# A change to a kernel

A Trainium2 kernel in raw Bass. Each change is traced through the code before it is run; then its result is given, and at the end why.

## The inputs

From the reference program:

~~~python
kernel_name = 'mk_audio_tower_d1_tok_audfeat4096_r4_a85da6'
~~~

The reference program's inputs, by name, type and shape:

~~~text
x: float32 [32, 750, 320]
L0_tok_w1: float32 [1024, 2560]
L0_tok_w2: float32 [1024, 512]
L0_tok_ln_pre_w: float32 [2560]
L0_tok_ln_post_w: float32 [1024]
L0_attn_wq_a: float32 [256, 1024]
L0_attn_q_a_ln_w: float32 [256]
L0_attn_wq_b: float32 [4096, 256]
L0_attn_wkv_a: float32 [128, 1024]
L0_attn_kv_a_ln_w: float32 [64]
L0_attn_wkv_b: float32 [6144, 64]
L0_attn_wo: float32 [1024, 4096]
L0_ffn_base_W: float32 [1024, 1024]
L0_ffn_base_b: float32 [1024]
L0_ffn_router_W: float32 [15, 1024]
L0_ffn_router_b: float32 [15]
L0_ffn_A: float32 [8, 16, 1024]
L0_ffn_B: float32 [8, 1024, 16]
L0_ffn_expert_map: int32 [15]
~~~

## The kernel

This version passes the check below. Parts that the changes do not touch are left out, as marked.

~~~python
import math
from contextlib import ExitStack
import numpy as np
import concourse.bass as bass
from concourse import mybir
F32 = mybir.dt.float32
F32R = mybir.dt.float32r
BF16 = mybir.dt.bfloat16
I32 = mybir.dt.int32
ALU = mybir.AluOpType
ACT = mybir.ActivationFunctionType
AX = mybir.AxisListType
P = 128
BATCH, SEQ = 32, 94
TOK = BATCH * SEQ
TILES = -(-TOK // P)
TOKP = TILES * P
DIN = 2560
KIN = DIN // P
HID = 512
DM = 1024
KM = DM // P
QR, KR, RO = 256, 64, 64
# ... lines 24 to 26 left out
GROUPS, GB = 8, 4
# ... lines 28 to 30 left out
RMS_EPS, LN_EPS = 1e-6, 1e-5
SCALE = float((NOPE + RO) ** -0.5 * (0.1 * math.log(128.0) + 1.0) ** 2)
# ... lines 33 to 36 left out
def stage(k, m, d, unroll, n):
    place = (m - d) % unroll
    body = k + (m - d - place) // unroll
    item = body * unroll + place
    if isinstance(k, int) and not 0 <= item < n:
        return None
    return item, place, body
def first(item, n):
    return isinstance(item, int) and item < n
def run_steps(eng, n, depth, unroll, body, last=0):
# ... lines 47 to 60 left out
        self.eng, self.sem, self.per_step = eng, sem, per_step
# ... lines 62 to 87 left out
class Memory:
# ... lines 89 to 91 left out
    def sb(self, name, shape, dt=F32):
        return self.ctx.enter_context(self.nc.sbuf_tensor(f"{self.name}_{name}", shape, dt))
    def ps(self, name, shape, dt=F32):
        return self.ctx.enter_context(self.nc.psum_tensor(f"{self.name}_{name}", shape, dt))
    def sem(self, name):
        return self.ctx.enter_context(self.nc.semaphore(f"{self.name}_{name}"))
    def stored(self, name, n):
        return [Memory.whole.enter_context(self.nc.semaphore(f"{self.name}_{name}{i}")) for i in range(n)]
    def sems(self, name, n):
        return [self.sem(f"{name}{i}") for i in range(n)]
class Splitter:
    RING = 4
# ... lines 104 to 106 left out
        mem = Memory(nc, Memory.whole, "split")
# ... lines 108 to 112 left out
    def pieces(self, raw, sources):
        part = WeightPieces()
        part.of, part.raw, part.sources = self, raw, sources
        part.before, part.loads, part.ring = self.done, list(self.loads), len(raw)
        self.done += len(sources)
        assert part.before % self.RING == 0
        for n in range(len(sources)):
            self.loads[n % len(raw)] += 16
        return part
class WeightPieces:
    def into(self, parts):
        self.parts = parts
    def load(self, sp, n):
        split = self.before + n - self.ring + 1
# ... lines 127 to 146 left out
    def wait(self, eng, n):
        eng.wait_ge(self.of.lo_done, self.before + n + 1)
def three_pass(nc, outs, xhi, xlo, his, los, start, stop, onto=False):
    for x, ws, a, b in ((xlo, his, start, False), (xhi, los, False, False), (xhi, his, False, stop)):
        for o, w in zip(outs, ws):
            last = nc.tensor.matmul(o, x, w, start=a, stop=b, skip_group_check=onto)
    return last
def tok_up(nc, d, split, ident):
    with ExitStack() as ctx:
        mem = Memory(nc, ctx, "up")
        w_hi = mem.sb("w_hi", [P, KIN, 2 * HID], F32R)
        w_lo = mem.sb("w_lo", [P, KIN, 2 * HID], F32R)
        CW = KCH * P
# ... lines 160 to 163 left out
        junk = mem.sb("junk", [P, CW], BF16)
# ... lines 165 to 178 left out
        raw_in = mem.sems("raw_in", NCH)
        xs_in = mem.sems("xs_in", 2)
# ... lines 181 to 189 left out
        gt_stored = mem.sems("gt_stored", 2)
        link_sem = mem.sem("link")
# ... lines 192 to 196 left out
        def _(sp):
            def body(k, m):
                s = stage(k, m, 0, 2, TILES)
                if s is not None:
                    load(s[0])
                s = stage(k, m, 1, 2, TILES)
                if s is not None:
                    t, b, _ = s
                    sp.wait_ge(gt_done, t + 1)
                    sp.dma_start(d["g_t"][t], gt[b][:]).then_inc(gt_stored[b], 16)
            def load(t):
                for c in range(NCH):
# ... lines 209 to 211 left out
                    if first(t, 1) and c == 0:
                        sp.dma_start(fac[:], d["pre_ln"]).then_inc(fac_in, 16)
                        sp.dma_start(ident[:], d["ident"]).then_inc(ident_in, 16)
# ... lines 215 to 224 left out
        def _(act):
            act.wait_ge(fac_in, 16)
            def body(k, m):
                s = stage(k, m, 0, 2, TILES)
                if s is not None:
                    t, b, _ = s
                    for c in range(NCH):
# ... lines 232 to 234 left out
                        nc.scalar.activation(x_hi[c][:], raw[c][:], ACT.Copy).then_inc(hi_done, 1)
# ... lines 236 to 246 left out
                if s is not None:
# ... lines 248 to 252 left out
                    nc.scalar.activation(sil[b][:], ps_h[b][:, HID:2 * HID], ACT.Silu,
                                         scale=r[b][:, 0:1]).then_inc(sil_done, 1)
# ... lines 255 to 257 left out
                    nc.scalar.activation(gt[b][:], ps_t[b][:], ACT.Copy).then_inc(gt_done, 1)
            run_steps(act, TILES, DEPTH, 2, body)
        @block.vector
        def _(dve):
            link = Link(dve, link_sem, INV_SQRT_LINKS + 2)
            dve.wait_ge(fac_in, 16)
            def body(k, m):
                s = stage(k, m, 0, 2, TILES)
                if s is not None:
                    t, b, _ = s
                    link.step(t)
                    for c in range(NCH):
                        dve.wait_ge(hi_done, 4 * t + c + 1)
                        nc.vector.tensor_tensor(x_lo[c][:], raw[c][:], x_hi[c][:], ALU.subtract).then_inc(lo_done, 1)
# ... lines 272 to 275 left out
                if s1 is not None:
                    t, b, _ = s1
                    dve.wait_ge(sil_done, t + 1)
                    nc.vector.scalar_tensor_tensor(g[b][:], ps_h[b][:, 0:HID], r[b][:, 0:1], sil[b][:],
                                                   ALU.mult, ALU.mult).then_inc(g_done, 1)
# ... lines 281 to 290 left out
        def _(pe):
            pe.wait_ge(ident_in, 16)
            def body(k, m):
                s = stage(k, m, 0, 2, TILES)
                s1 = stage(k, m, 1, 2, TILES)
                for c in range(NCH):
                    if s is not None:
# ... lines 298 to 301 left out
                        outs = [ps_h[b][:, 0:HID], ps_h[b][:, HID:2 * HID]]
                        for j in range(KCH):
                            n = KCH * c + j
                            if first(t, 1):
                                w1.wait(pe, 2 * n + 1)
                            last = three_pass(nc, outs, x_hi[c][:, j, :], x_lo[c][:, j, :],
# ... lines 308 to 310 left out
                    if c == 0 and s1 is not None:
# ... lines 312 to 315 left out
                        for j in range(HID // P):
                            last = nc.tensor.transpose(ps_t[b][:, P * j:P * j + P], g[b][:, P * j:P * j + P], ident[:])
                        last.then_inc(t_done, 1)
            run_steps(pe, TILES, DEPTH, 2, body)
def tok_down(nc, d, split, ring, ident, qn_hi, qn_lo, k_t):
    W = QR + KR + RO
    with ExitStack() as ctx:
# ... lines 323 to 335 stand in the diff
        root = [mem.sb(f"root{i}", [P, 4]) for i in range(2)]
        vec = [mem.sb(f"vec{i}", [P, 16]) for i in range(2)]
# ... lines 338 to 346 stand in the diff
        by_cos = mem.sb("by_cos", [P, RO])
        by_sin = mem.sb("by_sin", [P, RO])
        wqn = [mem.sb(f"wqn{i}", [P, QR]) for i in range(2)]
        wk = [mem.sb(f"wk{i}", [P, KR]) for i in range(2)]
        wqp = [mem.sb(f"wqp{i}", [P, 2, P]) for i in range(2)]
        wv = [mem.sb(f"wv{i}", [P, 2, KR]) for i in range(2)]
        wo = [[ring[2 * i + h][:, 0:DM] for h in range(2)] for i in range(2)]
# ... lines 354 to 365 stand in the diff
        eps = mem.sb("eps", [P, 1])
        eps_set = mem.sem("eps_set")
        const_in = mem.sem("const_in")
        g_in = mem.sems("g_in", 2)
        ghi_done = mem.sem("ghi_done")
        glo_done = mem.sem("glo_done")
        y_made = mem.sem("y_made")
        ysq_done = mem.sem("ysq_done")
        yroot_done = mem.sem("yroot_done")
        z_done = mem.sem("z_done")
        r_done = mem.sem("r_done")
# ... lines 377 to 386 stand in the diff
        avar_done = mem.sem("avar_done")
        qk_done = mem.sem("qk_done")
        turns_in = mem.sems("turns_in", 2)
# ... lines 390 to 395 left out
        fold_in = mem.sems("fold_in", 2)
# ... lines 397 to 399 left out
        rope_out = mem.sem("rope_out")
        wq_stored = mem.stored("wq_stored", 2)
# ... lines 402 to 408 stand in the diff
        FOLD = {0: 0, 1: 1, 3: 2, 4: 3}
        assert PAIRS == TILES // U * len(FOLD)
# ... lines 411 to 419 left out
        def _(sp):
            def body(k, m):
                s = stage(k, m, 0, U, TILES)
                if s is not None:
                    t, u, kb = s
                    if not first(t, 2):
                        sp.wait_ge(glo_done, t - 1)
                    sp.dma_start(g_raw[u % 2][:], d["g_t"][t].rearrange("p (j c) -> p j c", j=4)).then_inc(g_in[u % 2], 16)
# ... lines 428 to 436 stand in the diff
                    if not first(t, 2):
                        sp.wait_ge(key_done, t - 1)
                    sp.dma_start(turns[u % 2][:], d["turns"][t]).then_inc(turns_in[u % 2], 16)
                s = fold(k, m)
                if s is not None:
# ... lines 442 to 444 left out
                    for dst, name in ((wqn, "wq_nope"), (wk, "wk"), (wqp, "wq_rope"), (wv, "wv")):
                        sp.dma_start(dst[b][:], d[name][p]).then_inc(fold_in[b], 16)
                    if first(p, 1):
                        ws.wait(sp, NW - 1)
                    for h in range(2):
                        sp.dma_start(wo[b][h], d["wo"][p][:, h, :]).then_inc(fold_in[b], 16)
            run_steps(sp, TILES, DEPTH, U, body)
# ... lines 452 to 458 stand in the diff
                    p, b, turn = s
                    pool.wait_ge(fold_in[b], 96 * turn + 96)
                    if not first(p, 2):
                        pool.wait_ge(wq_stored[b], 16 * turn)
                    nc.gpsimd.tensor_tensor(wq_out[b][:, :, P:2 * P], wqp[b][:], qln[:].unsqueeze(2).broadcast_to((P, 2, P)),
                                            ALU.mult).then_inc(rope_out, 1)
                s1 = stage(k, m, D_Y, U, TILES)
# ... lines 466 to 475 left out
                if s is not None:
# ... lines 477 to 483 left out
                    pool.wait_ge(qk_done, t + 1)
# ... lines 485 to 488 left out
                    for one in range(2):
                        out, x, sines = pairs[0][:, :, one], pairs[1][:, :, 1 - one], pairs[2][:, :, one]
                        last = nc.gpsimd.tensor_tensor(out, x, sines, ALU.mult)
# ... lines 492 to 495 left out
                    nc.gpsimd.tensor_tensor(qk[b][:, QR + KR:W], by_cos[:], by_sin[:], ALU.add).then_inc(key_done, 1)
# ... lines 497 to 502 left out
            for b in range(2):
                pool.wait_ge(y_stored[b], 16 * TILES // 2)
                pool.wait_ge(wq_stored[b], 16 * PAIRS // 2)
# ... lines 506 to 512 stand in the diff
                if n == 0 and not first(p, 2):
# ... lines 514 to 543 stand in the diff
                        last = nc.scalar.activation(wq_out[b][:, c, 0:P], ps_f[:, P * c:P * c + P], ACT.Copy,
                                                    scale=qln[:, c:c + 1])
                    last.then_inc(f_out, 1)
                s = stage(k, m, D_Y, U, TILES)
                if s is not None:
                    t, u, kb = s
                    b = u % 2
                    act.wait_ge(y_made, t + 1)
# ... lines 552 to 560 stand in the diff
                if f is not None:
                    fold_half(f, 0)
                if s is not None:
# ... lines 564 to 566 left out
                    nc.scalar.activation(y[b][:], z[:], ACT.Copy, scale=vec[b][:, 1:2]).then_inc(y_done, 1)
                    act.wait_ge(yvar_done, t + 1)
                    nc.scalar.activation(root[b][:, 3:4], vec[b][:, 6:7], ACT.Sqrt).then_inc(yvroot_done, 1)
                s = stage(k, m, D_A, U, TILES)
# ... lines 571 to 576 stand in the diff
                    if not first(t, 1):
                        act.wait_ge(asq_done, 2 * t)
                    nc.scalar.activation(junk_a[:, 0:QR], ps_a[b][:, 0:QR], ACT.Square, scale=QR ** -0.5,
                                         accum_out=ms[b][:, 1:2]).then_inc(asq_done, 1)
# ... lines 581 to 587 stand in the diff
                if s is not None:
                    t, u, kb = s
                    act.wait_ge(qk_turned, t + 1)
                    cols = bass.ts(t, P)
                    nc.scalar.activation(qn_hi[:, :, cols], ps_d[:, 0:2 * P].rearrange("p (c n) -> p c n", c=2),
                                         ACT.Copy).then_inc(qhi_done, 1)
                    nc.scalar.activation(k_t[:, cols], ps_d[:, 2 * P:3 * P], ACT.Copy).then_inc(qhi_done, 1)
            run_steps(act, TILES, DEPTH, U, body)
# ... lines 596 to 618 stand in the diff
                    b = u % 2
                    v = vec[b]
# ... lines 621 to 630 stand in the diff
                    dve.wait_ge(yroot_done, t + 1)
                    if not first(t, 2):
                        dve.wait_ge(yvroot_done, t - 1)
                    nc.vector.tensor_scalar(v[:, 0:1], ms[b][:, 0:1], RMS_EPS, -0.5, ALU.add, ALU.mult)
                    link(nc.vector.reciprocal(v[:, 1:2], root[b][:, 0:1]))
# ... lines 636 to 639 left out
                    link(nc.vector.scalar_tensor_tensor(v[:, 3:4], v[:, 1:2], v[:, 1:2], v[:, 5:6], ALU.mult, ALU.mult))
                    nc.vector.tensor_scalar(v[:, 6:7], v[:, 3:4], LN_EPS, None, ALU.add).then_inc(yvar_done, 1)
                    dve.wait_ge(yvroot_done, t + 1)
# ... lines 643 to 672 stand in the diff
                    cols = bass.ts(t, P)
                    dve.wait_ge(qhi_done, 2 * t + 2)
                    nc.vector.tensor_tensor(qn_lo[:, :, cols], ps_d[:, 0:2 * P].rearrange("p (c n) -> p c n", c=2),
                                            qn_hi[:, :, cols], ALU.subtract).then_inc(qlo_done, 1)
# ... lines 677 to 682 left out
        def _(pe):
# ... lines 684 to 697 left out
            def fold_v(f, n):
                p, b, turn = f
                pe.wait_ge(f_out, 3 * p + 1 + n)
                for h in range(2):
# ... lines 702 to 720 stand in the diff
                s = stage(k, m, D_Y, U, TILES)
# ... lines 722 to 737 stand in the diff
                if late:
                    fold_q(f, 0)
                if late or (s is None and f is not None):
                    fold_q(f, 1)
                if f is not None:
                    fold_v(f, 0)
# ... lines 744 to 758 stand in the diff
                s = stage(k, m, D_Q, U, TILES)
                if s is not None:
                    t, u, kb = s
                    pe.wait_ge(qk_done, t + 1)
# ... lines 763 to 766 left out
                    for j in range(3):
                        last = nc.tensor.transpose(ps_d[:, P * j:P * j + P], qk[u % 2][:, P * j:P * j + P], ident[:])
                    last.then_inc(qk_turned, 1)
            run_steps(pe, TILES, DEPTH, U, body)
def attention(nc, d, wvo, ident, qn_hi, qn_lo, k_t):
    with ExitStack() as ctx:
        mem = Memory(nc, ctx, "attn")
# ... lines 774 to 788 left out
        bias = [mem.sb(f"bias{i}", [P, 8]) for i in range(2)]
# ... lines 790 to 802 left out
        w_in = mem.sems("w_in", 2)
# ... lines 804 to 823 left out
        o_stored = mem.sems("o_stored", 2)
# ... lines 825 to 832 left out
        U = 2 * GROUPS
# ... lines 834 to 843 left out
        def _(sp):
            sp.dma_start(w_raw[0][:], d["wq_pair"][0]).then_inc(w_in[0], 16)
            for dst, name in ((sin, "sin"), (cos, "cos"), (mask, "mask")):
                sp.dma_start(dst[:], d[name]).then_inc(table_in, 16)
            for n in range(Splitter.RING):
                wvo.load(sp, n)
            def body(k, m):
                s = stage(k, m // GROUPS, -1, 2, PAIRS) if m % GROUPS == 0 else None
                if s is not None:
                    p, w, kb = s
                    if not first(p, 2):
                        sp.wait_ge(w_lo_done, 2 * p - 2)
                    sp.dma_start(w_raw[w][:], d["wq_pair"][p]).then_inc(w_in[w], 16)
                s = stage(k, m, D_O, U, N)
                if s is not None:
                    j, u, kb = s
                    g = u % GROUPS
                    sp.wait_ge(o_done, j + 1)
                    sp.dma_start(d["o_t"][:, 2 * kb + u // GROUPS, GT * g:GT * g + GT],
                                 o_t[u % 2][:]).then_inc(o_stored[u % 2], 16)
# ... lines 864 to 867 left out
        def _(pe):
# ... lines 869 to 873 left out
            def body(k, m):
                s = stage(k, m, 0, U, N)
                if s is not None:
# ... lines 877 to 881 left out
                    for ps, at, sem, free in ((ps_r, P, rope_made, swap_done), (ps_l, 0, latent_made, latent_done)):
# ... lines 883 to 935 left out
        def _(act):
# ... lines 937 to 945 left out
            def body(k, m):
# ... lines 947 to 972 left out
                if s is not None:
                    j, u, kb = s
                    act.wait_ge(bias_done, j + 1)
                    for h in range(2):
                        for b in range(GB):
                            n = GB * h + b
                            part = slice(SEQ * b, SEQ * b + SEQ)
                            last = nc.scalar.activation(prob[u % NPR][0:SEQ, h, part], prob[u % NPR][0:SEQ, h, part], ACT.Exp,
                                                        bias=bias[u % 2][0:SEQ, n:n + 1], scale=SCALE,
# ... lines 982 to 987 left out
        def _(dve):
# ... lines 989 to 992 left out
            def split(w, p, c):
# ... lines 994 to 1065 left out
            def body(k, m):
                s = stage(k, m, 0, U, N)
                if s is not None:
                    j, u, kb = s
                    pool.wait_ge(swap_done, j + 1)
                    if not first(j, 1):
                        pool.wait_ge(rope_b_done, j)
                    nc.gpsimd.tensor_tensor(by_sin[:], swapped[:], sin[:], ALU.mult).then_inc(sin_done, 1)
                    pool.wait_ge(sin_done, j + 1)
                    if not first(j, 2):
                        pool.wait_ge(scored, j - 1)
                    nc.gpsimd.tensor_tensor(q_a[u % 2][64:P, :], by_cos[64:P, :], by_sin[64:P, :],
                                            ALU.add).then_inc(rope_a_done, 1)
                s = stage(k, m, D_N, U, N)
                if s is not None:
                    j, u, kb = s
                    pool.wait_ge(share_done, j + 1)
                    pool.wait_ge(rope_a_done, min(j + D_N + 1, N) if isinstance(j, int) else j + D_N + 1)
                    p4 = prob[u % NPR][0:SEQ, :, :].rearrange("p h (b k) -> p (h b) k", b=GB)
                    nc.gpsimd.tensor_tensor(p4, p4, share[u % 2][0:SEQ, :].unsqueeze(2).broadcast_to((SEQ, 8, SEQ)),
                                            ALU.mult).then_inc(prob_done, 1)
            run_steps(pool, N, DEPTH, U, body)
            pool.wait_ge(pad_stored, 16)
def attn_out(nc, d, wvo, wf, h_next, h_next_in):
    CH = 4
    NC = PAIRS // CH
    with ExitStack() as ctx:
        mem = Memory(nc, ctx, "out")
# ... lines 1094 to 1113 left out
            def body(k, m):
                s = stage(k, m, 0, 2, TILES)
                if s is not None:
                    load(s)
                s = stage(k, m, 1, 2, TILES)
                if s is not None:
                    t, b, kb = s
                    sp.wait_ge(h_done, t + 1)
                    sp.dma_start(d["h"][t], h[b][:]).then_inc(h_stored[b], 16)
# ... lines 1123 to 1144 left out
            def body(k, m):
                s = stage(k, m, 0, 2, TILES)
                if s is None:
                    return
                t, b, kb = s
                for c in range(NC):
                    act.wait_ge(raw_in[c], 16 * t + 16)
                    if not first(t, 1):
                        act.wait_ge(x_used, NC * t + (c - NC + 1))
                    nc.scalar.activation(x_hi[c][:], raw[c][:], ACT.Copy).then_inc(hi_done, 1)
                    if first(t, 1):
                        for n in range(CH * c, CH * c + CH):
                            wvo.split_hi(act, n)
# ... lines 1158 to 1160 left out
            def body(k, m):
                s = stage(k, m, 0, 2, TILES)
                if s is not None:
                    t, b, kb = s
                    for c in range(NC):
                        dve.wait_ge(hi_done, NC * t + c + 1)
                        nc.vector.tensor_tensor(x_lo[c][:], raw[c][:], x_hi[c][:], ALU.subtract).then_inc(lo_done, 1)
                        if first(t, 1):
                            for n in range(CH * c, CH * c + CH):
                                wvo.split_lo(dve, n)
                s = stage(k, m, 1, 2, TILES)
                if s is not None:
                    t, b, kb = s
                    dve.wait_ge(x_used, NC * t + NC)
                    dve.wait_ge(y_in[b], 16 * kb + 16)
                    if not first(t, 2):
                        dve.wait_ge(h_stored[b], 16 * kb)
                    nc.vector.tensor_tensor(h[b][:], ps_h[b][:], y[b][:], ALU.add).then_inc(h_done, 1)
            run_steps(dve, TILES, DEPTH, 2, body)
        @block.tensor
        def _(pe):
            def body(k, m):
                s = stage(k, m, 0, 2, TILES)
                if s is None:
                    return
                t, b, kb = s
                outs = [ps_h[b][:, 0:512], ps_h[b][:, 512:1024]]
                if not first(t, 2):
                    pe.wait_ge(h_done, t - 1)
                for c in range(NC):
                    pe.wait_ge(lo_done, NC * t + c + 1)
                    for j in range(CH):
                        n = CH * c + j
                        if first(t, 1):
                            wvo.wait(pe, n)
                        last = three_pass(nc, outs, x_hi[c][:, j, :], x_lo[c][:, j, :],
                                          [w_hi[:, n, 0:512], w_hi[:, n, 512:1024]],
                                          [w_lo[:, n, 0:512], w_lo[:, n, 512:1024]], n == 0, n == PAIRS - 1)
                    last.then_inc(x_used, 1)
            run_steps(pe, TILES, DEPTH, 2, body)
ER = EXP * RANK
FW = DM + ER + NR + 1
# ... lines 1203 to 1205 left out
def ffn(nc, d, wf, h, h_in, ident):
    with ExitStack() as ctx:
        mem = Memory(nc, ctx, "ffn")
# ... lines 1209 to 1214 left out
        bias = mem.sb("bias", [P, DM])
# ... lines 1216 to 1223 left out
        xn = [mem.sb(f"xn{i}", [P, DM]) for i in range(2)]
        xt_hi = [mem.sb(f"xt_hi{i}", [P, KM, P], F32R) for i in range(2)]
        xt_lo = [mem.sb(f"xt_lo{i}", [P, KM, P], F32R) for i in range(2)]
# ... lines 1227 to 1241 left out
        ps_x = [mem.ps(f"ps_x{i}", [P, 4, P]) for i in range(2)]
        const_in = mem.sem("const_in")
        bias_in = mem.sem("bias_in")
        xn_done = mem.sem("xn_done")
        x_turned = mem.sem("x_turned")
        xhi_done = mem.sem("xhi_done")
        xlo_done = mem.sem("xlo_done")
# ... lines 1249 to 1259 left out
        link_sem = mem.sem("link")
        table_sem = mem.sem("table")
        block = ctx.enter_context(nc.Block())
        D_X, D_M, D_L = 1, 2, 3
        DEPTH = 4
        U = 6
# ... lines 1266 to 1269 left out
            def body(k, m):
                s = stage(k, m, D_L + 1, U, TILES)
                if s is not None:
                    t, u, kb = s
                    sp.wait_ge(o_done, t + 1)
                    sp.dma_start(d["out"][t], o[u % 2][:]).then_inc(o_stored[u % 2], 16)
                s = stage(k, m, 0, U, TILES)
                if s is None:
                    return
                t, u, kb = s
                if not first(t, 3):
                    sp.wait_ge(res_done, t - 2)
                    sp.wait_ge(xn_done, t - 2)
                    sp.dma_start(h[u % 3][:], d["h"][t]).then_inc(h_in[u % 3], 16)
                if first(t, 1):
                    sp.dma_start(bias[:], d["base_b"]).then_inc(bias_in, 16)
                if isinstance(t, int) and t == 1:
                    for n in range(EARLY, KM + 1):
                        wf.load(sp, n)
                    for dst, name in ((rbias, "router_b"), (lower, "lower"), (numbers, "numbers"), (emap, "emap")):
                        sp.dma_start(dst[:], d[name]).then_inc(const_in, 16)
# ... lines 1291 to 1296 left out
            def body(k, m):
                s = stage(k, m, 0, U, TILES)
                if s is not None:
                    t, u, kb = s
                    pool.wait_ge(h_in[u % 3], 16 * nth(kb, u, 3))
                    if not first(t, 3):
                        pool.wait_ge(o_done, t - 2)
                    nc.gpsimd.tensor_tensor(res[u % 3][:], h[u % 3][:], bias[:], ALU.add).then_inc(res_done, 1)
# ... lines 1305 to 1337 left out
        def _(dve):
            link = Link(dve, link_sem, INV_SQRT_LINKS + 4 + 11)
            table_link = Link(dve, table_sem, 0)
            def body(k, m):
                s = stage(k, m, D_L, U, TILES)
                if s is not None:
                    t, u, kb = s
                    ps = ps_o[u % 2][2]
# ... lines 1346 to 1385 left out
                if s is not None:
# ... lines 1387 to 1395 left out
                    if not first(t, 2):
                        dve.wait_ge(x_turned, 2 * t - 2)
                    nc.vector.tensor_scalar(xn[u % 2][:], hh[:], vec[:, 8:9], vec[:, 11:12], ALU.subtract,
                                            ALU.mult).then_inc(xn_done, 1)
# ... lines 1400 to 1406 left out
                if s is not None:
                    t, u, kb = s
                    dve.wait_ge(hhi_done, t + 1)
                    nc.vector.tensor_tensor(ht_lo[:], ps_x[0][:, 0, :], ht_hi[:], ALU.subtract).then_inc(hlo_done, 1)
# ... lines 1411 to 1425 left out
        def _(pe):
            def base(s, blocks):
                t, u, kb = s
                for n in blocks:
                    if n % 4 == 0:
                        pe.wait_ge(xlo_done, 2 * t + n // 4 + 1)
                    if first(t, 1):
                        wf.wait(pe, n)
# ... lines 1434 to 1439 left out
            def turn(s):
                t, u, kb = s
                pe.wait_ge(xn_done, t + 1)
                if not first(t, D_L - D_X + 1):
                    pe.wait_ge(hlo_done, t - (D_L - D_X))
                for c in range(2):
                    if not first(t, 1):
                        pe.wait_ge(xlo_done, 2 * t + (c - 1))
# ... lines 1448 to 1450 left out
                    last.then_inc(x_turned, 1)
            def body(k, m):
# ... lines 1453 to 1463 left out
                if sl is not None:
                    t, u, kb = sl
                    pe.wait_ge(hw_done, t + 1)
                    pe.wait_ge(xlo_done, min(2 * t + 2 * (D_L - D_X) + 1, 2 * TILES) if isinstance(t, int)
                               else 2 * t + 2 * (D_L - D_X) + 1)
                    nc.tensor.transpose(ps_x[0][:, 0, :], hw[:], ident[:]).then_inc(hw_turned, 1)
                if s is not None:
                    base(s, range(4, 7))
                if sl is not None:
                    t, u, kb = sl
                    pe.wait_ge(hlo_done, t + 1)
                    if first(t, 1):
                        wf.wait(pe, KM)
# ... lines 1477 to 1484 left out
def build(nc, d):
    with ExitStack() as ctx:
        Memory.whole = ctx
        mem = Memory(nc, ctx, "all")
        ident = mem.sb("ident", [P, P])
        split = Splitter(nc)
        tok_up(nc, d, split, ident)
        shared = Memory(nc, ctx, "shared")
        ring = [shared.sb(f"ring{i}", [P, FW]) for i in range(split.RING)]
        with ExitStack() as kept:
# ... lines 1495 to 1497 left out
            k_t = mem.sb("k_t", [P, TOKP])
# ... lines 1499 to 1503 left out
        h_in = shared.sems("h_in", 3)
        attn_out(nc, d, wvo, wf, h, h_in)
        ffn(nc, d, wf, h, h_in, ident)
def rope_tables():
# ... lines 1508 to 1520 left out
    return (np.ascontiguousarray(np.tile(cos, (1, GB)), dtype=np.float32),
            np.ascontiguousarray(np.tile(sin, (1, GB)), dtype=np.float32))
def blocks(w):
    return w.reshape(-1, P, w.shape[1]).transpose(1, 0, 2)
def kernel(x, L0_tok_w1, L0_tok_w2, L0_tok_ln_pre_w, L0_tok_ln_post_w, L0_attn_wq_a, L0_attn_q_a_ln_w,
# ... lines 1526 to 1541 left out
    wf = np.zeros((DM, FW), f32)
    wf[:, :DM] = np.asarray(L0_ffn_base_W).T
    wf[:, DM:DM + ER] = np.asarray(L0_ffn_A).reshape(ER, DM).T
    wf[:, DM + ER:DM + ER + NR] = np.asarray(L0_ffn_router_W).T
    cos, sin = rope_tables()
    q, key = np.arange(SEQ)[:, None], np.arange(SEQ)[None, :]
    mask = np.zeros((P, SEQ), f32)
    mask[:SEQ] = np.where(key <= q, 0.0, MASKED)
    i, j = np.arange(NR)[:, None], np.arange(NR)[None, :]
    def on_all(a):
        return np.broadcast_to(np.asarray(a)[None], (P, *np.asarray(a).shape))
    turns = np.stack([a[:RO, np.arange(TOKP) % SEQ].T for a in (cos, sin)], axis=1).reshape(TILES, P, 2, RO)
    arrays = {
        "x_rows": x_rows,
        "x_t": x_t,
        "w1": blocks(np.asarray(L0_tok_w1).T),
# ... lines 1558 to 1563 stand in the diff
        "wq_nope": wq_b[:, :, :NOPE].reshape(PAIRS, P, QR),
        "wq_rope": wq_rope,
        "wk": wkv_b[:, :, :NOPE].reshape(PAIRS, P, KR),
        "wv": wkv_b[:, :, NOPE:].transpose(0, 2, 1, 3),
        "wo": wo,
        "wf": blocks(wf),
        "lora_b": np.asarray(L0_ffn_B).transpose(0, 2, 1).reshape(P, 1, DM),
        "base_b": on_all(L0_ffn_base_b),
        "router_b": on_all(L0_ffn_router_b),
        "emap": on_all(np.asarray(L0_ffn_expert_map)),
# ... lines 1574 to 1577 left out
        "ident": np.eye(P, dtype=f32),
# ... lines 1579 to 1592 left out
~~~

## The check

Each version is built for the chip and then run in the instruction-level simulator with its race detector on. The run must end, and the outputs must be finite and agree with the reference within bounds. A version can fail by a data race, a semaphore race, a deadlock, NaN or inf, wrong values, a read of memory that it has not written, or a refusal by the build. The simulator fills memory that was never written with NaN and refuses most reads of bytes that still belong to an earlier tile.

## Change 1, to the kernel above

~~~diff
--- before.py
+++ after.py
@@ -323,13 +323,19 @@
         mem = Memory(nc, ctx, "down")
         w2_hi = mem.sb("w2_hi", [P, 4, DM], F32R)
         w2_lo = mem.sb("w2_lo", [P, 4, DM], F32R)
-        wa_hi = mem.sb("wa_hi", [P, KM, W], F32R)
-        wa_lo = mem.sb("wa_lo", [P, KM, W], F32R)
+        assert KM * W == TOKP
+        wa = k_t[:].rearrange("p (n w) -> p n w", n=KM)
+        w2n = [mem.sb(f"w2n{i}", [P, KM, P]) for i in range(2)]
+        wga_hi = mem.sb("wga_hi", [P, 4, W], F32R)
+        wga_lo = mem.sb("wga_lo", [P, 4, W], F32R)
+        mean_of = mem.sb("mean_of", [P, P])
+        post_col = mem.sb("post_col", [P, KM])
         post = mem.sb("post", [P, DM])
         kvw = mem.sb("kvw", [P, KR])
         g_raw = [mem.sb(f"g_raw{i}", [P, 4, P]) for i in range(2)]
-        g_hi = [mem.sb(f"g_hi{i}", [P, 4, P], F32R) for i in range(2)]
-        g_lo = [mem.sb(f"g_lo{i}", [P, 4, P], F32R) for i in range(2)]
+        NG = 6
+        g_hi = [mem.sb(f"g_hi{i}", [P, 4, P], F32R) for i in range(NG)]
+        g_lo = [mem.sb(f"g_lo{i}", [P, 4, P], F32R) for i in range(NG)]
         junk = mem.sb("junk", [P, DM], BF16)
         junk_a = mem.sb("junk_a", [P, QR + KR], BF16)
         ms = [mem.sb(f"ms{i}", [P, 3]) for i in range(2)]
@@ -338,9 +344,7 @@
         bn = mem.sb("bn", [P, 12])
         z = mem.sb("z", [P, DM])
         y = [mem.sb(f"y{i}", [P, DM]) for i in range(2)]
-        xn = [mem.sb(f"xn{i}", [P, DM]) for i in range(2)]
-        xt_hi = mem.sb("xt_hi", [P, KM, P], F32R)
-        xt_lo = mem.sb("xt_lo", [P, KM, P], F32R)
+        norm = [mem.sb(f"norm{i}", [P, 2]) for i in range(3)]
         qk = [mem.sb(f"qk{i}", [P, W]) for i in range(2)]
         kr = [mem.sb(f"kr{i}", [P, RO]) for i in range(2)]
         turns = [mem.sb(f"turns{i}", [P, 2, RO]) for i in range(2)]
@@ -354,12 +358,10 @@
         qln = mem.sb("qln", [P, 2])
         wq_out = [mem.sb(f"wq_out{i}", [P, 2, 2 * P]) for i in range(2)]
         wv_out = [mem.sb(f"wv_out{i}", [P, DM]) for i in range(2)]
-        NW = 4 + KM
-        ws = split.pieces(ring, [d["w2"][:, n, :] for n in range(4)] + [d["wa"][:, n, :] for n in range(KM)])
-        ws.into([(w2_hi[:, n, :], w2_lo[:, n, :], None) for n in range(4)] +
-                [(wa_hi[:, n, :], wa_lo[:, n, :], None) for n in range(KM)])
-        ps_y = mem.ps("ps_y", [P, DM])
-        ps_x = [mem.ps(f"ps_x{i}", [P, 4, P]) for i in range(2)]
+        NW = 4
+        ws = split.pieces(ring, [d["w2"][:, n, :] for n in range(4)])
+        ws.into([(w2_hi[:, n, :], w2_lo[:, n, :], None) for n in range(4)])
+        ps_y = [mem.ps(f"ps_y{i}", [P, DM]) for i in range(2)]
         ps_a = [mem.ps(f"ps_a{i}", [P, 512]) for i in range(2)]
         ps_d = mem.ps("ps_d", [P, 512])
         ps_f = mem.ps("ps_f", [P, 512])
@@ -377,10 +379,16 @@
         y_done = mem.sem("y_done")
         yvar_done = mem.sem("yvar_done")
         yvroot_done = mem.sem("yvroot_done")
-        xn_done = mem.sem("xn_done")
-        x_turned = mem.sem("x_turned")
-        xhi_done = mem.sem("xhi_done")
-        xlo_done = mem.sem("xlo_done")
+        norm_done = mem.sem("norm_done")
+        wa_in = mem.sem("wa_in")
+        w2n_in = mem.sems("w2n_in", 2)
+        ones_set = mem.sem("ones_set")
+        mean_made = mem.sem("mean_made")
+        centred = mem.sem("centred")
+        wp_done = mem.sem("wp_done")
+        wga_made = mem.sem("wga_made")
+        wga_hi_done = mem.sem("wga_hi_done")
+        wga_lo_done = mem.sem("wga_lo_done")
         a_made = mem.sem("a_made")
         asq_done = mem.sem("asq_done")
         aroot_done = mem.sem("aroot_done")
@@ -402,7 +410,8 @@
         wv_stored = mem.stored("wv_stored", 2)
         link_sem = mem.sem("link")
         block = ctx.enter_context(nc.Block())
-        D_Y, D_X, D_A, D_Q = 1, 3, 3, 4
+        D_Y, D_A, D_Q = 1, 3, 4
+        CENTRE_AT = 2
         DEPTH = 4
         U = 6
         D_F = 2
@@ -428,9 +437,8 @@
                     if first(t, 1):
                         for n in range(NW):
                             ws.load(sp, n)
-                            if n == Splitter.RING - 1:
-                                for dst, name in ((post, "post_ln"), (kvw, "kv_ln"), (qln, "q_ln")):
-                                    sp.dma_start(dst[:], d[name]).then_inc(const_in, 16)
+                        for dst, name in ((post, "post_ln"), (kvw, "kv_ln"), (qln, "q_ln"), (post_col, "post_col")):
+                            sp.dma_start(dst[:], d[name]).then_inc(const_in, 16)
                 s = stage(k, m, D_A, U, TILES)
                 if s is not None:
                     t, u, kb = s
@@ -452,7 +460,8 @@
         @block.gpsimd
         def _(pool):
             nc.gpsimd.memset(eps[:], RMS_EPS).then_inc(eps_set, 1)
-            pool.wait_ge(const_in, 48)
+            nc.gpsimd.memset(mean_of[:], 1.0 / DM).then_inc(ones_set, 1)
+            pool.wait_ge(const_in, 64)
             def body(k, m):
                 s = fold(k, m)
                 if s is not None:
@@ -506,7 +515,22 @@
                 pool.wait_ge(wv_stored[b], 16 * PAIRS // 2)
         @block.scalar
         def _(act):
+            act.dma_start(wa, d["wa"]).then_inc(wa_in, 16)
+            for j in range(2):
+                act.dma_start(w2n[j][:], d["w2n"][:, j]).then_inc(w2n_in[j], 16)
             act.wait_ge(eps_set, 1)
+            def spread():
+                act.wait_ge(const_in, 64)
+                for n in range(KM):
+                    act.wait_ge(centred, n + 1)
+                    nc.scalar.activation(wa[:, n, :], wa[:, n, :], ACT.Copy,
+                                         scale=post_col[:, n:n + 1]).then_inc(wp_done, 1)
+            def fold_hi():
+                for j in range(4):
+                    act.wait_ge(wga_made, j + 1)
+                    if j + 2 < 4:
+                        act.dma_start(w2n[j % 2][:], d["w2n"][:, j + 2]).then_inc(w2n_in[j % 2], 16)
+                    nc.scalar.activation(wga_hi[:, j, :], ps_a[j % 2][:, 0:W], ACT.Copy).then_inc(wga_hi_done, 1)
             def fold_half(f, n):
                 p, b, turn = f
                 act.wait_ge(f_made, 3 * p + 2 + n)
@@ -514,30 +538,24 @@
                     act.wait_ge(wv_stored[b], 16 * turn)
                 nc.scalar.activation(wv_out[b][:, 512 * n:512 * n + 512], ps_f[:], ACT.Copy).then_inc(f_out, 1)
             def body(k, m):
-                s = stage(k, m, D_X, U, TILES)
-                if s is not None:
-                    t, u, kb = s
-                    if not first(t, 1):
-                        act.wait_ge(a_made, t)
-                    for h in range(2):
-                        act.wait_ge(x_turned, 2 * t + h + 1)
-                        nc.scalar.activation(xt_hi[:, 4 * h:4 * h + 4, :], ps_x[h][:], ACT.Copy).then_inc(xhi_done, 1)
                 s = stage(k, m, 0, U, TILES)
                 if s is not None:
                     t, u, kb = s
                     act.wait_ge(g_in[u % 2], 16 * nth(kb, u))
-                    if not first(t, 2):
-                        act.wait_ge(y_made, t - 1)
-                    nc.scalar.activation(g_hi[u % 2][:], g_raw[u % 2][:], ACT.Copy).then_inc(ghi_done, 1)
+                    if not first(t, NG):
+                        act.wait_ge(a_made, t - NG + 1)
+                    nc.scalar.activation(g_hi[u][:], g_raw[u % 2][:], ACT.Copy).then_inc(ghi_done, 1)
                     if first(t, 1):
                         for n in range(NW):
                             ws.split_hi(act, n)
+                if isinstance(k, int) and k == 0 and m == CENTRE_AT:
+                    spread()
                 f = fold(k, m)
                 if f is not None:
                     p, b, turn = f
                     act.wait_ge(f_made, 3 * p + 1)
                     if first(p, 1):
-                        act.wait_ge(const_in, 48)
+                        act.wait_ge(const_in, 64)
                     if not first(p, 2):
                         act.wait_ge(wq_stored[b], 16 * turn)
                     for c in range(2):
@@ -552,9 +570,9 @@
                     if not first(t, 1):
                         act.wait_ge(ysq_done, t)
                     if not first(t, 2):
-                        act.wait_ge(xn_done, t - 1)
+                        act.wait_ge(norm_done, t - 1)
                     act.wait_ge(z_done, t + 1)
-                    nc.scalar.activation(junk[:], ps_y[:], ACT.Square, scale=DM ** -0.5,
+                    nc.scalar.activation(junk[:], ps_y[b][:], ACT.Square, scale=DM ** -0.5,
                                          accum_out=ms[b][:, 0:1]).then_inc(ysq_done, 1)
                     act.wait_ge(ysq_done, t + 1)
                     nc.scalar.activation(root[b][:, 0:1], ms[b][:, 0:1], ACT.Sqrt, bias=eps[:, 0:1]).then_inc(yroot_done, 1)
@@ -571,6 +589,8 @@
                 if s is not None:
                     t, u, kb = s
                     b = u % 2
+                    if first(t, 1):
+                        fold_hi()
                     act.wait_ge(a_made, t + 1)
                     if not first(t, 2):
                         act.wait_ge(qk_done, t - 1)
@@ -581,7 +601,9 @@
                     nc.scalar.activation(junk_a[:, QR:QR + KR], ps_a[b][:, QR:QR + KR], ACT.Square, scale=KR ** -0.5,
                                          accum_out=ms[b][:, 2:3]).then_inc(asq_done, 1)
                     act.wait_ge(asq_done, 2 * t + 2)
-                    nc.scalar.activation(root[b][:, 1:3], ms[b][:, 1:3], ACT.Sqrt, bias=eps[:, 0:1]).then_inc(aroot_done, 1)
+                    act.wait_ge(norm_done, t + 1)
+                    nc.scalar.activation(root[b][:, 1:3], ms[b][:, 1:3], ACT.Sqrt, bias=eps[:, 0:1],
+                                         scale=norm[u % 3][:, 1:2]).then_inc(aroot_done, 1)
                 if f is not None:
                     fold_half(f, 1)
                 s = stage(k, m, D_Q, U, TILES)
@@ -596,23 +618,27 @@
         @block.vector
         def _(dve):
             link = Link(dve, link_sem, 19)
-            def body(k, m):
-                s = stage(k, m, D_X, U, TILES)
-                if s is not None:
-                    t, u, kb = s
-                    for h in range(2):
-                        dve.wait_ge(xhi_done, 2 * t + h + 1)
-                        nc.vector.tensor_tensor(xt_lo[:, 4 * h:4 * h + 4, :], ps_x[h][:], xt_hi[:, 4 * h:4 * h + 4, :],
-                                                ALU.subtract).then_inc(xlo_done, 1)
+            def centre():
+                dve.wait_ge(mean_made, 1)
+                for n in range(KM):
+                    nc.vector.tensor_tensor(wa[:, n, :], wa[:, n, :], ps_d[:, 0:W], ALU.subtract).then_inc(centred, 1)
+            def fold_lo():
+                for j in range(4):
+                    dve.wait_ge(wga_hi_done, j + 1)
+                    nc.vector.tensor_tensor(wga_lo[:, j, :], ps_a[j % 2][:, 0:W], wga_hi[:, j, :],
+                                            ALU.subtract).then_inc(wga_lo_done, 1)
+            def body(k, m):
                 s = stage(k, m, 0, U, TILES)
                 if s is not None:
                     t, u, kb = s
                     dve.wait_ge(ghi_done, t + 1)
-                    nc.vector.tensor_tensor(g_lo[u % 2][:], g_raw[u % 2][:], g_hi[u % 2][:],
+                    nc.vector.tensor_tensor(g_lo[u][:], g_raw[u % 2][:], g_hi[u][:],
                                             ALU.subtract).then_inc(glo_done, 1)
                     if first(t, 1):
                         for n in range(NW):
                             ws.split_lo(dve, n)
+                if isinstance(k, int) and k == 0 and m == CENTRE_AT:
+                    centre()
                 s = stage(k, m, D_Y, U, TILES)
                 if s is not None:
                     t, u, kb = s
@@ -621,10 +647,9 @@
                     dve.wait_ge(y_made, t + 1)
                     if not first(t, 1):
                         dve.wait_ge(y_done, t)
-                        dve.wait_ge(xn_done, t)
                     if first(t, 1):
-                        dve.wait_ge(const_in, 48)
-                    nc.vector.tensor_tensor(z[:], ps_y[:], post[:], ALU.mult).then_inc(z_done, 1)
+                        dve.wait_ge(const_in, 64)
+                    nc.vector.tensor_tensor(z[:], ps_y[b][:], post[:], ALU.mult).then_inc(z_done, 1)
                     dve.wait_ge(z_done, t + 1)
                     nc.vector.bn_stats(bn[:, 0:6], z[:, 0:512])
                     link(nc.vector.bn_stats(bn[:, 6:12], z[:, 512:1024]))
@@ -643,30 +668,32 @@
                     nc.vector.tensor_scalar(v[:, 15:16], v[:, 6:7], -0.5, None, ALU.mult)
                     link(nc.vector.reciprocal(v[:, 7:8], root[b][:, 3:4]))
                     newton(nc, link, v[:, 15:16], v[:, 7:8], v[:, 8:9])
-                    link(nc.vector.tensor_tensor(v[:, 7:8], v[:, 7:8], v[:, 1:2], ALU.mult))
-                    if not first(t, 2):
-                        dve.wait_ge(x_turned, 2 * t - 2)
-                    nc.vector.tensor_scalar(xn[b][:], z[:], v[:, 4:5], v[:, 7:8], ALU.subtract,
-                                            ALU.mult).then_inc(xn_done, 1)
+                    s3 = norm[u % 3]
+                    link(nc.vector.tensor_tensor(s3[:, 0:1], v[:, 7:8], v[:, 1:2], ALU.mult))
+                    nc.vector.tensor_tensor(s3[:, 1:2], s3[:, 0:1], s3[:, 0:1], ALU.mult).then_inc(norm_done, 1)
                 s = stage(k, m, D_A, U, TILES)
                 if s is not None:
                     t, u, kb = s
                     b = u % 2
                     v = vec[b]
+                    s3 = norm[u % 3]
+                    if first(t, 1):
+                        fold_lo()
                     dve.wait_ge(aroot_done, t + 1)
-                    nc.vector.tensor_scalar(v[:, 9:11], ms[b][:, 1:3], RMS_EPS, None, ALU.add)
+                    nc.vector.tensor_scalar(v[:, 9:11], ms[b][:, 1:3], s3[:, 1:2], RMS_EPS, ALU.mult, ALU.add)
                     link(nc.vector.reciprocal(v[:, 11:13], root[b][:, 1:3]))
                     link(nc.vector.tensor_tensor(v[:, 13:15], v[:, 11:13], v[:, 11:13], ALU.mult))
                     link(nc.vector.tensor_tensor(v[:, 13:15], v[:, 13:15], v[:, 9:11], ALU.mult))
                     link(nc.vector.tensor_scalar(v[:, 13:15], v[:, 13:15], -0.5, 1.5, ALU.mult, ALU.add))
-                    link(nc.vector.tensor_tensor(v[:, 11:13], v[:, 11:13], v[:, 13:15], ALU.mult))
+                    link(nc.vector.scalar_tensor_tensor(v[:, 11:13], v[:, 11:13], s3[:, 0:1], v[:, 13:15], ALU.mult,
+                                                        ALU.mult))
                     if not first(t, 2):
                         dve.wait_ge(qk_turned, t - 1)
                         dve.wait_ge(key_done, t - 1)
                     nc.vector.tensor_scalar(qk[b][:, 0:QR], ps_a[b][:, 0:QR], v[:, 11:12], None, ALU.mult)
                     nc.vector.scalar_tensor_tensor(qk[b][:, QR:QR + KR], ps_a[b][:, QR:QR + KR], v[:, 12:13],
                                                    kvw[:], ALU.mult, ALU.mult)
-                    nc.vector.tensor_copy(kr[b][:], ps_a[b][:, QR + KR:W]).then_inc(qk_done, 1)
+                    nc.vector.tensor_scalar(kr[b][:], ps_a[b][:, QR + KR:W], s3[:, 0:1], None, ALU.mult).then_inc(qk_done, 1)
                 s = stage(k, m, D_Q, U, TILES)
                 if s is not None:
                     t, u, kb = s
@@ -702,19 +729,27 @@
                     last = nc.tensor.matmul(ps_f[64 * h:64 * h + 64, :], wv[b][:, h, :],
                                             wo[b][h][:, 512 * n:512 * n + 512], start=True, stop=True)
                 last.then_inc(f_made, 1)
+            def column_means():
+                pe.wait_ge(ones_set, 1)
+                pe.wait_ge(wa_in, 16)
+                for n in range(KM):
+                    last = nc.tensor.matmul(ps_d[:, 0:W], mean_of[:], wa[:, n, :], start=(n == 0), stop=(n == KM - 1))
+                last.then_inc(mean_made, 1)
+            def fold_a():
+                for j in range(4):
+                    pe.wait_ge(w2n_in[j % 2], 16 * (j // 2 + 1))
+                    if j >= 2:
+                        pe.wait_ge(wga_lo_done, j - 1)
+                    for n in range(KM):
+                        if j == 0:
+                            pe.wait_ge(wp_done, n + 1)
+                        last = nc.tensor.matmul(ps_a[j % 2][:, 0:W], w2n[j % 2][:, n, :], wa[:, n, :],
+                                                start=(n == 0), stop=(n == KM - 1))
+                    last.then_inc(wga_made, 1)
             def body(k, m):
                 f = fold(k, m)
-                s = stage(k, m, D_X, U, TILES)
-                if s is not None:
-                    t, u, kb = s
-                    pe.wait_ge(xn_done, t + 1)
-                    for h in range(2):
-                        if not first(t, 1):
-                            pe.wait_ge(xlo_done, 2 * t + (h - 1))
-                        for j in range(4):
-                            n = 4 * h + j
-                            last = nc.tensor.transpose(ps_x[h][:, j, :], xn[u % 2][:, P * n:P * n + P], ident[:])
-                        last.then_inc(x_turned, 1)
+                if isinstance(k, int) and k == 0 and m == CENTRE_AT:
+                    column_means()
                 late = f is not None and first(f[0], 1)
                 if f is not None and not late:
                     fold_q(f, 0)
@@ -722,16 +757,16 @@
                 if s is not None:
                     t, u, kb = s
                     pe.wait_ge(glo_done, t + 1)
-                    if not first(t, 1):
-                        pe.wait_ge(z_done, t)
-                        pe.wait_ge(ysq_done, t)
-                    outs = [ps_y[:, 0:512], ps_y[:, 512:1024]]
+                    if not first(t, 2):
+                        pe.wait_ge(z_done, t - 1)
+                        pe.wait_ge(ysq_done, t - 1)
+                    outs = [ps_y[u % 2][:, 0:512], ps_y[u % 2][:, 512:1024]]
                     for n in range(4):
                         if n == 2 and f is not None and not late:
                             fold_q(f, 1)
                         if first(t, 1):
                             ws.wait(pe, n)
-                        last = three_pass(nc, outs, g_hi[u % 2][:, n, :], g_lo[u % 2][:, n, :],
+                        last = three_pass(nc, outs, g_hi[u][:, n, :], g_lo[u][:, n, :],
                                           [w2_hi[:, n, 0:512], w2_hi[:, n, 512:1024]],
                                           [w2_lo[:, n, 0:512], w2_lo[:, n, 512:1024]], n == 0, n == 3)
                     last.then_inc(y_made, 1)
@@ -744,15 +779,14 @@
                 s = stage(k, m, D_A, U, TILES)
                 if s is not None:
                     t, u, kb = s
+                    if first(t, 1):
+                        fold_a()
+                        pe.wait_ge(wga_lo_done, 4)
                     if not first(t, 2):
                         pe.wait_ge(qk_done, t - 1)
-                    for n in range(KM):
-                        if n % 4 == 0:
-                            pe.wait_ge(xlo_done, 2 * t + n // 4 + 1)
-                        if first(t, 1):
-                            ws.wait(pe, 4 + n)
-                        last = three_pass(nc, [ps_a[u % 2][:, 0:W]], xt_hi[:, n, :], xt_lo[:, n, :],
-                                          [wa_hi[:, n, :]], [wa_lo[:, n, :]], n == 0, n == KM - 1)
+                    for n in range(4):
+                        last = three_pass(nc, [ps_a[u % 2][:, 0:W]], g_hi[u][:, n, :], g_lo[u][:, n, :],
+                                          [wga_hi[:, n, :]], [wga_lo[:, n, :]], n == 0, n == 3)
                     last.then_inc(a_made, 1)
                 if f is not None:
                     fold_v(f, 1)
@@ -1558,6 +1592,8 @@
         "pre_ln": np.asarray(L0_tok_ln_pre_w).reshape(KIN, P).T,
         "w2": blocks(np.asarray(L0_tok_w2).T),
         "post_ln": on_all(L0_tok_ln_post_w),
+        "post_col": np.asarray(L0_tok_ln_post_w).reshape(KM, P).T,
+        "w2n": blocks(np.asarray(L0_tok_w2)).reshape(P, KM, 4, P).transpose(0, 2, 1, 3),
         "wa": blocks(np.concatenate([np.asarray(L0_attn_wq_a).T, np.asarray(L0_attn_wkv_a).T], axis=1)),
         "q_ln": np.asarray(L0_attn_q_a_ln_w).reshape(2, P).T,
         "kv_ln": on_all(L0_attn_kv_a_ln_w),
~~~

### Trace

1. The diff, in order.
 - Buffers: `wa_hi/wa_lo`, `xn`, `xt_hi/xt_lo` go. `wa` becomes a view of `k_t`. New are `w2n` x2, `wga_hi/lo`, `mean_of`, `post_col`, `norm` x3. `g_hi/g_lo` grow to NG = 6.
 - Weight pieces: NW 12 → 4. PSUM: `ps_x` goes, `ps_y` doubles.
 - Semaphores: the xn/x_turned/xhi/xlo set goes; `norm_done`, `wa_in`, `w2n_in`, `ones_set`, `mean_made`, `centred`, `wp_done` and `wga_*` come.
 - SP: a fourth constant, so `const_in` reaches 64. Pool: memset of `mean_of`.
 - ACT: three DMAs, `spread`, `fold_hi`, a new wait before `g_hi`, and a scaled Sqrt.
 - DVE: `centre`, `fold_lo`, `norm`, a rescaled RMS.
 - PE: `column_means`, `fold_a`, and the A stage from g with `wga`.
 - Host: `post_col`, `w2n`.

2. Space. TOK = 3008, so TILES = 24 and TOKP = 3072; KM*W = 8*384 = 3072, so the assert holds. Bytes per partition removed: 24576 + 8192 + 8192 = 40960. Added: w2n 8192, wga 12288, mean_of 512, post_col 32, g 16384, norm 24 = 37432. SBUF shrinks. PSUM banks: ps_y 4, ps_a 2, ps_d 1, ps_f 1 = 8, which is exactly the eight banks.

3. Is the algebra the same? Before, xn = (z − mean z)·s with z = y·post, and A = xn·wa. Since Σ(z_d − mean z)wa_dc = Σ z_d(wa_dc − colmean_c), centring first and then scaling row d by post_d is right, and the code does it in that order. `mean_of` = 1/1024 summed over 8 blocks of 128 rows gives the column mean on every output partition. `post_col` = reshape(KM, P).T gives d = 128n + p, matching `blocks`. `w2n` is [p, n, j, c] transposed to [p, j, n, c], so `d["w2n"][:, j]` is [P, 8, 128]. With lhsT = w2n[d, h], the matmul yields Σ_d w2[d,h]·wa'[d,c], whose rows h match `g_hi[:, n, :]`.

4. RMS rescale: s3[0] = s, s3[1] = s². Sqrt(s²·ms + eps), then `v[9:11]` = ms·s² + eps, and the final factor is multiplied by s. `kr` is multiplied by s directly. Padding rows give y = 0, s about 3e5, s² about 1e11 times ms = 0, so all stays finite.

5. Can the `k_t` alias clash? The DMA fills it; PE waits `wa_in` 16 before `column_means`; DVE `centre` waits `mean_made`; ACT `spread` waits `centred` n+1; PE in `fold_a` waits `wp_done` n+1. The first true write of `k_t` is ACT at D_Q, after `act.wait_ge(qk_turned, t + 1)`. That follows qk_done 1, hence a_made 1, which PE raises after all of `fold_a`. The Trainium skill states that matmuls start and complete in program order, so every read of `wa` is over by then.

6. `ps_d` hosts the means at m = 2. PE's next use is the D_Q transposes of tile 0 at step 4. In between PE has waited `wp_done` 8, which implies `centred` 8, so DVE's eight reads are finished.

7. `fold_a` by hand. j=0 fills ps_a[0], j=1 ps_a[1]. ACT reads ps_a[0] after wga_made 1; DVE reads it only after wga_hi_done 1, so the two never share a bank. j=2 waits `wga_lo_done` 1, j=3 waits 2. w2n[0] is reloaded after ACT sees wga_made 1, with PE done reading; PE j=2 waits 16*(2//2+1) = 32. `w2n_in[j]` has one DMA in flight at a time. Then PE waits `wga_lo_done` 4 before tile 0 writes ps_a[0], which also covers tile 1 on ps_a[1].

8. Deadlock at m = 2? PE runs `column_means` first, needing only the memset and DMA. DVE does g_lo of tile 2, then `centre`. ACT does g_hi of tile 2, then `spread`, needing `centred` and const_in 64. SP issues the constants at t = 0 behind four loads; their split targets are at most `before`. No cycle. At step 3, PE does D_Y tile 2 and `fold_v(f, 0)` ahead of `fold_a`; ACT and DVE put their D_Y work ahead of `fold_hi`/`fold_lo`, and the second `fold_half`/`fold_v` comes after on both sides. Consistent. The body of `run_steps` is left out; the existing `first(t, 1)` guards rely on integer k in the first trip just as `k == 0` does.

9. Six-deep g. Tile 6 writes g_hi[0] after a_made ≥ 6−6+1 = 1: tile 0's last reader, the A stage, is done, and so is D_Y, which came earlier on PE. Tile 23 waits a_made 18, i.e. tile 17. g_lo follows through ghi_done. A of tile t−6 runs at step t−3, so nothing stalls. `g_raw` is still guarded by `glo_done, t - 1`.

10. `ps_y[u % 2]`: tile t waits z_done and ysq_done t−1, which cover both readers of tile t−2. ACT's Square waits z_done t+1, so DVE and ACT are serial on that bank.

11. Removed `dve.wait_ge(xn_done, t)`: z's remaining readers are the bn_stats pair, with the second one linked, and ACT's y, covered by `y_done, t`. ACT's ms/root reuse now waits `norm_done, t - 1`, raised after DVE consumed them.

12. `norm[u % 3]`: is s3[:, 1:2], which has no link, visible to DVE at D_A? DVE waits `aroot_done, t + 1`, and ACT raises it after waiting `norm_done, t + 1`; closed transitively. Overwrite by tile t+3 happens at step t+4, after DVE's aroot_done wait at step t+3. 6 % 3 = 0, so slots keep step across bodies.

13. Link count stays 19: the D_Y multiply remains one link, and D_A has five before and five after. Old and new links carry the same read-after-write pairs.

14. Constants: 4 × 16 = 64, and each changed wait asks for 64. Ring reuse for `wo` waits `ws.wait(sp, 3)`, all four pieces; `before` advances by 4, so the modulo assert for later pieces holds.

15. Operand legality: the fold and mean matmuls are F32 with F32, the A stage F32R with F32R, each 384 columns within one bank. ACT issues plain DMAs, which the Trainium skill lists as a hardware queue. DVE ops take at most one PSUM tensor.

16. Weighing: no fault was met. The riskiest access is `wa` living in `k_t`, closed by `act.wait_ge(qk_turned, t + 1)` behind a_made. The remaining doubt is in left-out lines. The forecast is that the check will be passed.

Verdict before the run: it passes the check (chance of passing: 84 in 100).

### Result

The version passed the check. It also gave the right result on a Trainium2 chip.

## Why change 1 passed

A near version deadlocked:

~~~text
DeadlockException: Deadlock detected!
simulate(): machine quiescent with 17 timeline(s) still parked — deadlock:
  Core 0: PE waits for ACT, ACT waits for PE.
  The program has branches, so an instruction said to be still to come may never run.
  Core 0: PE is stuck at I-4299 (Matmult, kernel.py:729): down_f_out (Sem173) is 3 and must be >= 4. ACT I-2659 (Activation, kernel.py:564) would add 1, but comes 7 instructions after I-2648, where ACT is stuck; 20 more instructions would add to it.
[cut]
~~~

From that version to this one:

~~~diff
--- before.py
+++ after.py
@@ -412,5 +412,5 @@
         block = ctx.enter_context(nc.Block())
         D_Y, D_A, D_Q = 1, 3, 4
-        CENTRE_AT, FOLD_AT = 2, 3
+        CENTRE_AT = 2
         DEPTH = 4
         U = 6
@@ -551,6 +551,4 @@
                 if isinstance(k, int) and k == 0 and m == CENTRE_AT:
                     spread()
-                if isinstance(k, int) and k == 0 and m == FOLD_AT:
-                    fold_hi()
                 f = fold(k, m)
                 if f is not None:
@@ -592,4 +590,6 @@
                     t, u, kb = s
                     b = u % 2
+                    if first(t, 1):
+                        fold_hi()
                     act.wait_ge(a_made, t + 1)
                     if not first(t, 2):
@@ -640,6 +640,4 @@
                 if isinstance(k, int) and k == 0 and m == CENTRE_AT:
                     centre()
-                if isinstance(k, int) and k == 0 and m == FOLD_AT:
-                    fold_lo()
                 s = stage(k, m, D_Y, U, TILES)
                 if s is not None:
@@ -680,4 +678,6 @@
                     v = vec[b]
                     s3 = norm[u % 3]
+                    if first(t, 1):
+                        fold_lo()
                     dve.wait_ge(aroot_done, t + 1)
                     nc.vector.tensor_scalar(v[:, 9:11], ms[b][:, 1:3], s3[:, 1:2], RMS_EPS, ALU.mult, ALU.add)
~~~

The easiest place to break was the order of the one-time fold inside step m = 3. There PE runs `fold_v(f, 0)` before `fold_a()`, and `fold_v` begins with `pe.wait_ge(f_out, 3 * p + 1 + n)`. With `FOLD = {0: 0, 1: 1, 3: 2, 4: 3}` and `D_F = 2`, that step carries p = 1, so PE needs `f_out` 4. This matches the message: "is 3 and must be >= 4". The fourth increment is `last.then_inc(f_out, 1)` after ACT's `wq_out` copies.

In the near version ACT called `fold_hi()` ahead of those copies. It would wait on `wga_made`, which only `fold_a` raises, and PE could not reach `fold_a`. The message names PE's wait and the ACT activation queued behind I-2648. It does not print what I-2648 is; it is likely the `wga_made` wait.

In this version `if first(t, 1): fold_hi()` stands in ACT's D_A stage, after the `f_out` copies and `fold_half(f, 0)`, as `fold_a()` follows `fold_v(f, 0)` on PE. `fold_lo()` moved the same way. Left before DVE's D_Y stage, it would hold back `z_done`, which ACT awaits before `fold_hi` (not run).

The rule comes from the code and the message: two engines that wait on each other must meet those waits in a compatible order.

The trace in hindsight. Step 8 decided it: it placed `fold_v(f, 0)` ahead of `fold_a` on PE and D_Y work ahead of `fold_hi`/`fold_lo` on ACT and DVE. It did not name the edge the near version broke, ACT's `f_out` increment 4 before `fold_hi`; step 16 put the main risk in `k_t` instead.

Step 13 is false in "carry the same read-after-write pairs": the D_Y link used to order `v[:, 7:8]` before `xn`, and now orders `s3[:, 0:1]` before its square. The `s3[:, 1:2]` pair rests on `norm_done` and `aroot_done`, as step 12 shows.

Step 8 leaned on the left-out `run_steps` for integer k in the first trips; the pass settles that the one-time calls ran.

To carry over. When a one-time exchange between engines is added to a pipelined step, list each engine's waits and increments in that step in program order, and check that no engine waits, ahead of its part of the exchange, for an increment that another engine makes only after its own part.
